# A change to a kernel

A Trainium2 kernel in raw Bass for eight cores. Each change is traced through the code before it is run; then its result is given, and at the end why.

## The inputs

From the reference program:

~~~python
kernel_name = 'mk_macaron_d1_jaxref_r8_aea259'
_drawn_inputs = setup_inputs
def setup_inputs(seed: int=0):
    np.random.seed(seed)
    _w = jnp.asarray
    def _L0_attn_setup():
        import jax, jax.numpy as jnp
        import numpy as np
        NUM_HEADS = 16
        key = jax.random.key(seed)
        ks = jax.random.split(key, 11)
        B, S, D = (4, 128, 128)
        M = 128
        hd = D // NUM_HEADS
        s = 0.02
        return {'x': jax.random.normal(ks[0], (B, S, D), jnp.float32), 'Wq': jax.random.normal(ks[1], (D, D), jnp.float32) * s, 'bq': jax.random.normal(ks[2], (D,), jnp.float32) * s, 'Wk': jax.random.normal(ks[3], (D, D), jnp.float32) * s, 'bk': jax.random.normal(ks[4], (D,), jnp.float32) * s, 'Wv': jax.random.normal(ks[5], (D, D), jnp.float32) * s, 'bv': jax.random.normal(ks[6], (D,), jnp.float32) * s, 'Wo': jax.random.normal(ks[7], (D, D), jnp.float32) * s, 'bo': jax.random.normal(ks[8], (D,), jnp.float32) * s, 'rel_k': jax.random.normal(ks[9], (2 * M + 1, hd), jnp.float32), 'rel_v': jax.random.normal(ks[10], (2 * M + 1, hd), jnp.float32)}
    _L0_attn_in = _L0_attn_setup()
    def _L0_ffn_setup():
        import jax, jax.numpy as jnp
        import numpy as np
        HIDDEN = 128
        INTER = 512
        key = jax.random.key(seed)
        k1, k2, k3, k4, k5 = jax.random.split(key, 5)
        hidden_states = jax.random.normal(k1, (4, 256, HIDDEN), dtype=jnp.float32)
        W1 = jax.random.normal(k2, (HIDDEN, INTER), dtype=jnp.float32) * (1.0 / np.sqrt(HIDDEN))
        b1 = jax.random.normal(k3, (INTER,), dtype=jnp.float32) * 0.02
        W2 = jax.random.normal(k4, (INTER, HIDDEN), dtype=jnp.float32) * (1.0 / np.sqrt(INTER))
        b2 = jax.random.normal(k5, (HIDDEN,), dtype=jnp.float32) * 0.02
        return {'hidden_states': hidden_states, 'W1': W1, 'b1': b1, 'W2': W2, 'b2': b2}
    _L0_ffn_in = _L0_ffn_setup()
    _d = {'L0_attn_x': _L0_attn_in['x'], 'L0_attn_Wq': _L0_attn_in['Wq'], 'L0_attn_bq': _L0_attn_in['bq'], 'L0_attn_Wk': _L0_attn_in['Wk'], 'L0_attn_bk': _L0_attn_in['bk'], 'L0_attn_Wv': _L0_attn_in['Wv'], 'L0_attn_bv': _L0_attn_in['bv'], 'L0_attn_Wo': _L0_attn_in['Wo'], 'L0_attn_bo': _L0_attn_in['bo'], 'L0_attn_rel_k': _L0_attn_in['rel_k'], 'L0_attn_rel_v': _L0_attn_in['rel_v'], 'L0_ffn_W1': _L0_ffn_in['W1'], 'L0_ffn_b1': _L0_ffn_in['b1'], 'L0_ffn_W2': _L0_ffn_in['W2'], 'L0_ffn_b2': _L0_ffn_in['b2']}
    _x0 = _d['L0_attn_x']
    _d['L0_attn_x'] = jax.random.normal(jax.random.fold_in(jax.random.key(seed), 1), (8, 512, 128), dtype=_x0.dtype)
    del _x0
    return _d
def setup_inputs(seed=0):
    import zlib
    import numpy as np
    out = dict(_drawn_inputs(seed))
    spreads = {}
    factors = {'L0_attn_Wq': 6.465,
     'L0_attn_bq': 8.0,
     'L0_attn_Wk': 8.0,
     'L0_attn_bk': 8.0,
     'L0_attn_Wv': 7.096,
     'L0_attn_bv': 8.0,
     'L0_attn_bo': 3.181,
     'L0_attn_rel_k': 5.117,
     'L0_ffn_b1': 5.104,
     'L0_ffn_b2': 3.433}
    for name, (base, spread) in spreads.items():
        noise = np.random.default_rng([zlib.crc32(name.encode()), seed]).standard_normal(out[name].shape)
        drawn = base * np.exp(spread * noise) if base else spread * noise
        out[name] = jnp.asarray(drawn.astype(out[name].dtype))
    for name, factor in factors.items():
        out[name] = (out[name] * factor).astype(out[name].dtype)
    return out
~~~

## The kernel

This version passes the check below. Parts that the changes do not touch are left out, as marked.

~~~python
from contextlib import ExitStack
import numpy as np
import concourse.bass as bass
from concourse import mybir
F32 = mybir.dt.float32
BF16 = mybir.dt.bfloat16
ALU = mybir.AluOpType
ACT = mybir.ActivationFunctionType
AX = mybir.AxisListType.X
CORES = 8
P = 128
S, D = 512, 128
H, HD = 16, 8
INTER = 512
REL = 128
NC = S // P
UQ = 32
UPG = P // UQ
UNITS = S // UQ
COLS = H * UQ
HALF_S = S // 2
EPS = 1e-5
SCALE = float(HD) ** -0.5
PAIRS = [(0, 0), (0, 1), (0, 2), (1, 0), (1, 1), (1, 2), (2, 0), (2, 1)]
PARTS = 3
NP = len(PAIRS)
Q_ROWS = [slice(0, 3), slice(3, 6), slice(6, 8)]
HALF = NP * HD
TR0, TRW = 512, 1024
NEARW = 2 * REL + 1
TV0 = 2 * P - 1
TVW = 3 * P
QUAD = 4
TILES = P // (QUAD * HD)
ROWQ = QUAD * TILES
SUM_ROW = 3 * HD
W_BUFS = 3
WARM_NORM, WARM_SPLIT, WARM_END = 3, 3, 2
def seat(h):
    return (h // 3, h % 3, 0) if h < 12 else (h - 12, 0, 1)
BY_QUADRANT = sorted(range(H), key=lambda h: (seat(h)[2], seat(h)[1], seat(h)[0]))
def small_constants():
    p = np.arange(P)
    ident = np.eye(P, dtype=np.float32)
# ... lines 45 to 67 left out
CW = small_constants().shape[1]
C_PART, C_OWN = P, P + PARTS
C_GATHER = C_OWN + 2 * QUAD
C_SEL = C_GATHER + 2 * (P + H)
SEL_K, SEL_R, SEL_N = 0, 6, 18
def build(nc, x, wqT, wkT, wvT, woT, bq, bk, bv, bo, relk_rows, relv_ext, w1, b1, w2, b2, cst, stk, out):
    with ExitStack() as ctx:
        def sb(name, shape, dt=F32):
            return ctx.enter_context(nc.sbuf_tensor(name, shape, dt))
        def ps(name, shape):
            return ctx.enter_context(nc.psum_tensor(name, shape, F32))
        def sem(name):
            return ctx.enter_context(nc.semaphore(name))
        stack_q = nc.dram_tensor("stack_q", (3, H, HD, NP, S), BF16).ap()
        w1_sb = sb("w1_sb", [P, INTER])
        w2_sb = sb("w2_sb", [P, NC, D])
        wq_sb, wk_sb, wv_sb, wo_sb = (sb(n, [P, D]) for n in ("wq_sb", "wk_sb", "wv_sb", "wo_sb"))
# ... lines 85 to 90 left out
        ident = cst_sb[:, 0:P]
# ... lines 92 to 100 left out
        x1 = sb("x1", [P, NC, D])
        xn3 = sb("xn3", [P, D])
        st4, mv4, rstd4 = sb("st4", [P, NC, 6]), sb("mv4", [P, NC, 2]), sb("rstd4", [P, NC])
# ... lines 104 to 116 left out
        mx = [sb(f"mx{i}", [P, COLS]) for i in range(2)]
        top = [sb(f"top{i}", [P, UPG]) for i in range(2)]
        mb = [sb(f"mb{i}", [P, COLS]) for i in range(2)]
        rown = sb("rown", [P, H, HALF])
        o_sb = sb("o_sb", [P, 2, P])
        rden, att, attT = sb("rden", [P, H]), sb("att", [P, P]), sb("attT", [P, P])
        xn4 = [w[0][:, 0, NC * i:NC * i + NC, :] for i in range(2)]
        xnT = [w[0][:, 1, 0:NC, :].rearrange("p m t -> p (m t)"), xn2T[:]]
        hT = w[0][:, 3].rearrange("p (i m) t -> p i (m t)", m=NC)
        def room(buf, sizes):
            flat, at = w[buf][:].rearrange("p c h q -> p (c h q)"), np.cumsum([0] + sizes)
            return [flat[:, int(a):int(z)] for a, z in zip(at, at[1:])]
        x_in, xb, relk_f, relk_rest, relk_mix, relk_part, kp, k_rest = room(
            1, [S, S, NEARW, NEARW, NEARW, NEARW, PARTS * S // 2, S])
        x_in, xb = (t.rearrange("p (c d) -> p c d", c=NC) for t in (x_in, xb))
# ... lines 132 to 135 left out
        ps_s = ps("ps_s", [P, NC * COLS])
        ps_x = ps("ps_x", [P, 4 * 512])
        ps_m = ps_x[:, 0:512]
        ps_r = ps_x[:, 512:1024]
        def ps_o(G):
            return ps_x[:, 1024:1536] if G < NC - 1 else ps_s[:, 3 * COLS:4 * COLS]
        def post(G, i, n=P):
            if G == NC - 1:
                bank = (ps_s[:, 2 * COLS:3 * COLS], ps_s[:, 0:COLS], ps_s[:, COLS:2 * COLS], ps_m)[i]
                return bank[:, 0:n]
            return ps_x[:, 1536 + P * i:1536 + P * i + n]
        x_loaded, cst_loaded, up_loaded, down_loaded = sem("x_loaded"), sem("cst_loaded"), sem("up_loaded"), sem("down_loaded")
        qkv_loaded, stk_loaded, relk_loaded = sem("qkv_loaded"), sem("stk_loaded"), sem("relk_loaded")
        late_loaded, tv_loaded = sem("late_loaded"), sem("tv_loaded")
        zeros_set, halves_set, zeroed, qeo_zeroed = sem("zeros_set"), sem("halves_set"), sem("zeroed"), sem("qeo_zeroed")
        ones_set, seats_set = sem("ones_set"), sem("seats_set")
        stats, var_made, rstds, xn_made = sem("stats"), sem("var_made"), sem("rstds"), sem("xn_made")
        transposed, xnT_made = sem("transposed"), sem("xnT_made")
        up_done, relu_done, down_done = sem("up_done"), sem("relu_done"), sem("down_done")
        half_made, xb_made, x1_made, x1_biased = sem("half_made"), sem("xb_made"), sem("x1_made"), sem("x1_biased")
        q_done, k_done, later_q_done, v_done = sem("q_done"), sem("k_done"), sem("later_q_done"), sem("v_done")
        k_part, q_part = [[sem(f"{n}_part{i}") for i in range(PARTS)] for n in "kq"]
        k_left, q_left, later_q, later_q_left = sem("k_left"), sem("q_left"), sem("later_q"), sem("later_q_left")
        q_low, even_odd = sem("q_low"), [sem("even_odd1"), sem("even_odd2")]
        tr_step = sem("tr_step")
# ... lines 161 to 180 left out
        x_t = x.rearrange("(t p) d -> p t d", p=P)
# ... lines 182 to 189 left out
        N_LATE = len(late_loads) + NC
        def at_least(e, s, n):
            if n > 0:
                e.wait_ge(s, n)
        def lay_values(n):
            src, dst = ps_o(0).rearrange("p (c h d) -> p c h d", c=NC, d=HD), (v_pad, v_far)[n]
            for place in range(4):
                lo, hi, step = (place, 12, 3) if place < 3 else (12, H, 1)
                c0 = HD * (place % 3)
                yield dst[:, :, lo:hi:step, c0:c0 + HD], src[:, :, lo:hi:step, :]
        LAST_HALVES = [slice(NC // 2, NC), slice(0, NC // 2)]
        CHUNK_HALVES = [((0, 1), (2, 3))] * (NC - 1) + [((2, 3), (0, 1))]
        LATER = [slice(P, 2 * P), slice(2 * P, S)]
        N_STORED = 16 * 3 * PARTS
# ... lines 204 to 211 left out
        K_SHARE = [4, 6]
        def cast_keys(copy, share, hf):
            pairs = (slice(0, K_SHARE[hf]), slice(K_SHARE[hf], H // 2))[share]
            bank = (ps_s, ps_x)[hf].rearrange("p (a s) -> p a s", s=HALF_S)
            return copy(k2[:, pairs, HALF_S * hf:HALF_S * (hf + 1)], bank[:, pairs])
        def load_queries(sp, g, pause=False):
            q = slice(P * g, P * g + P)
            for hp in range(2):
                rows = slice(HALF * hp, HALF * hp + HALF)
                if pause and hp:
                    sp.wait_ge(scored, NC * (UPG * (g - 1) + 1) + 2)
                sp.dma_start(qh[rows, g % 2].rearrange("r (a hp) q -> r hp a q", hp=2)[:, hp],
                             stack_q[0].rearrange("(a hp) d c s -> hp (d c) a s", hp=2)[hp][:, :, q]
                             ).then_inc(q_ready[g], 16)
                if pause:
                    sp.wait_ge(scored, NC * (UPG * (g - 1) + hp) + NC)
                sp.dma_start(qq[rows, g % 2], stack_q[1 + hp].rearrange("h d c s -> (d c) h s")[:, :, q]
                             ).then_inc(q_ready[g], 16)
        block = ctx.enter_context(nc.Block())
        @block.sync
        def _(sp):
            sp.dma_start(x_in, x_t).then_inc(x_loaded, 16)
            for loads, loaded in ((cst_loads, cst_loaded), (up_loads, up_loaded), (relk_loads, relk_loaded), (down_loads, down_loaded),
                                  ([(stk_f, stk)], stk_loaded), (qkv_loads, qkv_loaded), (tv_loads, tv_loaded), (late_loads, late_loaded)):
                for dst, src in loads:
                    sp.dma_start(dst, src).then_inc(loaded, 16)
            for c in range(NC):
                sp.dma_start(relv_far[:, c, :],
                             bass.AP(relv_ext.tensor, c // 2 * 2 * TV0 * HD, [[0, P], [1, HD]])).then_inc(late_loaded, 16)
            for n, cols in enumerate(LATER):
                for i, pairs in enumerate(Q_ROWS):
                    sp.wait_ge(even_odd[n], 2 * (i + 1))
                    for k, src in enumerate((qp, qe, qo)):
                        sp.dma_start(stack_q[k].rearrange("h d c s -> (h d) c s")[:, pairs, cols],
                                     src[:, i:i + 1, cols].to_broadcast([P, len(range(NP)[pairs]), cols.stop - cols.start])
                                     ).then_inc(q_stored, 16)
                if n == 0:
                    sp.wait_ge(q_stored, N_STORED)
                    load_queries(sp, 1)
            sp.wait_ge(q_stored, 2 * N_STORED)
            for g in range(2, NC):
                sp.wait_ge(scored, NC * UPG * (g - 1))
                load_queries(sp, g, pause=g == NC - 1)
            for G in range(NC):
                sp.wait_ge(fin_made, G + 1)
                sp.dma_start(out_t[G], out_sb[G][:]).then_inc(out_stored, 16)
            sp.wait_ge(out_stored, 16 * NC)
        @block.tensor
        def _(pe):
            def transpose_half(i, hf):
                for m in (2 * hf, 2 * hf + 1):
                    pe.wait_ge(xn_made, NC * i + m + 1)
                    bank = ps_s[:, HALF_S * hf:HALF_S * hf + HALF_S] if i else ps_x[:, 512 * hf:512 * hf + HALF_S]
                    mm = pe.transpose(bank[:, P * (m % 2):P * (m % 2) + P], xn4[i][:, m, :], ident)
                mm.then_inc(transposed, 1)
            def warm(n, bank):
                for _ in range(n):
                    pe.matmul(bank, zeros[:, 0:P], zeros[:], start=True, stop=True)
            def stack_queries(i):
                pe.wait_ge(q_part[i], 1)
                for beta in range(4):
                    for b in range(4):
                        mm = pe.matmul(ps_x[:, 512 * b + P * beta:512 * b + P * beta + P],
                                       stk_bf[32 * b:32 * b + 32, SEL_R + PARTS * beta + i, :], qp[32 * b:32 * b + 32, i, 0:P],
                                       start=(i == 0 and beta == 0), stop=(i == PARTS - 1 and beta == 3), skip_group_check=True)
                if i == PARTS - 1:
                    mm.then_inc(q_stacked, 1)
            def stack_keys(hf):
                for i in range(PARTS):
                    pe.wait_ge(k_part[i], hf + 1)
                    for al in range(2):
                        for b in range(4):
                            mm = pe.matmul((ps_s, ps_x)[hf][:, 512 * b + HALF_S * al:512 * b + HALF_S * (al + 1)],
                                           stk_bf[32 * b:32 * b + 32, SEL_K + PARTS * al + i, :],
                                           kp[32 * b:32 * b + 32, i, HALF_S * hf:HALF_S * (hf + 1)],
                                           start=(i == 0 and al == 0), stop=(i == PARTS - 1 and al == 1), skip_group_check=True)
                mm.then_inc(k_stacked, 1)
            def project_later_queries():
                pe.matmul(ps_r[:, 0:HALF_S], wq_sb[:], xnT[1][:, HALF_S:S], start=True, stop=True).then_inc(later_q_done, 1)
            def project_value_bias():
                pe.wait_ge(late_loaded, 16 * N_LATE)
                pe.matmul(ps_s[:, S:S + P], bv_sb[:].to_broadcast([P, P]), wo_sb[:],
                          start=True, stop=True).then_inc(bias_row_done, 1)
            def project_values():
                for c in range(NC):
                    mm = pe.matmul(ps_o(0)[:, P * c:P * c + P], xnT[1][:, P * c:P * c + P], wv_sb[:], start=True, stop=True)
                mm.then_inc(v_done, 1)
# ... lines 299 to 322 left out
            def turn(u):
                pe.wait_ge(maxed, u + 1)
                at_least(pe, max_copied, u)
                for b in range(UPG):
                    mm = pe.transpose(ps_m[:, P * b:P * b + P], mx[u % 2][:, P * b:P * b + P], ident)
                mm.then_inc(max_turned, 1)
            def spread_max(u):
                pe.wait_ge(top_made, u + 1)
                for b in range(UPG):
                    mm = pe.transpose(ps_m[:, P * b:P * b + P], top[u % 2][:, b:b + 1].to_broadcast([P, P]), ident)
                mm.then_inc(max_known, 1)
# ... lines 334 to 391 left out
            def turn_attention(G):
                pe.wait_ge(att_made, G + 1)
                pe.transpose(post(G, 2), att[:], ident).then_inc(att_turned, 1)
            def project(G):
                pe.wait_ge(attT_made, G + 1)
                pe.matmul(post(G, 0), attT[:], wo_sb[:], start=True, stop=True).then_inc(projected, 1)
            def transpose_x2(G):
                pe.wait_ge(xn3_made, G + 1)
                pe.transpose(post(G, 0), xn3[:], ident).then_inc(x2_transposed, 1)
            def up(G):
                pe.wait_ge(xn3T_made, G + 1)
                for i in range(NC):
                    mm = pe.matmul(post(G, i), w1_sb[:, P * i:P * i + P], xn3T[:], start=True, stop=True)
                    if i == NC - 1 or G == NC - 1:
                        mm.then_inc(x2_up_done, 1)
# ... lines 407 to 410 left out
                    if G == NC - 1:
                        pe.wait_ge((h3_made, h3_last)[i % 2], (G + 1, 1)[i % 2] + i // 2)
                    mm = pe.matmul(post(G, 0), h3T[G % 2][:, i, :], w2_sb[:, i, :], start=(i == 0), stop=(i == NC - 1))
                mm.then_inc(x2_down_done, 1)
            pe.wait_ge(zeros_set, 1)
            def first_up(hf, half):
                for i in (2 * half, 2 * half + 1):
                    mm = pe.matmul(ps_s[:, HALF_S * (NC * hf + i):HALF_S * (NC * hf + i + 1)], w1_sb[:, P * i:P * i + P],
                                   xnT[0][:, HALF_S * hf:HALF_S * (hf + 1)], start=True, stop=True)
                mm.then_inc(up_done, 1)
            def first_down(hf):
                pe.wait_ge(relu_done, hf + 1)
                for m in (2 * hf, 2 * hf + 1):
                    for i in range(NC):
                        mm = pe.matmul(ps_x[:, 512 * (2 + hf) + P * (m % 2):512 * (2 + hf) + P * (m % 2) + P],
                                       hT[:, i, P * m:P * m + P], w2_sb[:, i, :], start=(i == 0), stop=(i == NC - 1))
                mm.then_inc(down_done, 1)
            def project_keys(hf):
                pe.matmul(ps_s[:, S * (2 + hf):S * (2 + hf) + HALF_S], wk_sb[:],
                          xnT[1][:, HALF_S * hf:HALF_S * (hf + 1)], start=True, stop=True).then_inc(k_done, 1)
            pe.wait_ge(cst_loaded, 16)
            transpose_half(0, 0)
            pe.wait_ge(up_loaded, 16 * len(up_loads))
            pe.wait_ge(xnT_made, 1)
            first_up(0, 0)
            transpose_half(0, 1)
            first_up(0, 1)
            pe.wait_ge(xnT_made, 2)
            first_up(1, 0)
            pe.wait_ge(down_loaded, 16 * len(down_loads))
            first_down(0)
            first_up(1, 1)
            first_down(1)
            pe.wait_ge(qkv_loaded, 16 * len(qkv_loads))
            transpose_half(1, 0)
            pe.wait_ge(xnT_made, 3)
            pe.matmul(ps_s[:, S:S + HALF_S], wq_sb[:], xnT[1][:, 0:HALF_S], start=True, stop=True).then_inc(q_done, 1)
            project_keys(0)
            pe.wait_ge(stk_loaded, 16)
            pe.wait_ge(x1_made, 2)
            stack_queries(0)
            warm(WARM_NORM, ps_s[:, 3 * S:4 * S])
            stack_queries(1)
            transpose_half(1, 1)
            stack_queries(2)
            pe.wait_ge(xnT_made, 4)
            project_keys(1)
            pe.wait_ge(q_left, 1)
            project_value_bias()
            warm(WARM_SPLIT, ps_s[:, 0:S])
            pe.wait_ge(k_left, 2)
            pe.wait_ge(bias_row_made, 1)
            stack_keys(0)
            pe.wait_ge(q_cast_act, 2)
            pe.wait_ge(q_cast_dve, 2)
            stack_keys(1)
            pe.wait_ge(tr_step, TR_STEPS)
            pe.wait_ge(k_cast_act, 1)
            pe.wait_ge(k_cast_dve, 1)
# ... lines 470 to 589 left out
            down(2)
            down(3)
        @block.scalar
        def _(act):
            def copy_half(i, hf):
                act.wait_ge(transposed, 2 * i + hf + 1)
                bank = ps_s[:, HALF_S * hf:HALF_S * hf + HALF_S] if i else ps_x[:, 512 * hf:512 * hf + HALF_S]
                act.copy(xnT[i][:, HALF_S * hf:HALF_S * (hf + 1)], bank).then_inc(xnT_made, 1)
            def evacuate(t, pair):
                g, j = divmod(t, UPG)
                if j == 0 and pair == 0:
                    at_least(act, w_read, g - W_BUFS + 1)
                    if g == 2:
                        act.wait_ge(q_stored, 2 * N_STORED)
                act.wait_ge(scored, NC * t + 2 * pair + 2)
                dst = w[g % W_BUFS][:, 2 * pair:2 * pair + 2, :, UQ * j:UQ * j + UQ].rearrange("p c h q -> p (c h) q")
                src = ps_s[:, 2 * COLS * pair:2 * COLS * (pair + 1)].rearrange("p (a q) -> p a q", q=UQ)
                act.copy(dst, src).then_inc(evacuated, 1)
            def exponent(u, chunks=slice(0, NC)):
                g, j = divmod(u, UPG)
                second = int(chunks == LAST_HALVES[1])
# ... lines 611 to 613 left out
            def copy_max(u):
                act.wait_ge(max_known, u + 1)
                at_least(act, shifted, u - 1)
                act.copy(mb[u % 2][:], ps_m).then_inc(max_copied, 1)
            def copy_o(G):
                act.wait_ge(o_done, G + 1)
                at_least(act, compacted, G)
                act.copy(o_sb[:].rearrange("p r q -> p (r q)"), ps_o(G)[:, 0:2 * P]).then_inc(o_copied, 1)
            def copy_attention(G):
                act.wait_ge(att_turned, G + 1)
                at_least(act, projected, G)
                act.copy(attT[:], post(G, 2)).then_inc(attT_made, 1)
            def copy_x2(G):
                act.wait_ge(x2_transposed, G + 1)
                act.copy(xn3T[:], post(G, 0)).then_inc(xn3T_made, 1)
            def relu(G):
                act.wait_ge(x2_up_done, G + 1)
                for i in range(NC):
                    ins = act.activation(h3T[G % 2][:, i, :], post(G, i), ACT.Relu, bias=b1_sb[:, i:i + 1])
                ins.then_inc(h3_made, 1)
            def relu_last():
                for i in (0, 2):
                    act.wait_ge(x2_up_done, NC + i)
                    act.activation(h3T[(NC - 1) % 2][:, i, :], post(NC - 1, i), ACT.Relu,
                                   bias=b1_sb[:, i:i + 1]).then_inc(h3_made, 1)
            def first_relu(hf, half):
                act.wait_ge(up_done, 2 * hf + half + 1)
                for i in (2 * half, 2 * half + 1):
                    ins = act.activation(hT[:, i, HALF_S * hf:HALF_S * (hf + 1)],
                                         ps_s[:, HALF_S * (NC * hf + i):HALF_S * (NC * hf + i + 1)], ACT.Relu,
                                         bias=b1_sb[:, i:i + 1])
                if half == 1:
                    ins.then_inc(relu_done, 1)
            def table_edges(n):
                rows, a, z = slice(HALF * n, HALF * n + HALF), TR0 - REL + n, TR0 + REL + n
                act.copy(tr[rows, 0:a], tr[rows, a:a + 1].to_broadcast([HALF, a])).then_inc(tr_step, 1)
                act.copy(tr[rows, z + 1:TRW], tr[rows, z:z + 1].to_broadcast([HALF, TRW - z - 1])).then_inc(tr_step, 1)
            copy_half(0, 0)
            first_relu(0, 0)
            copy_half(0, 1)
            first_relu(0, 1)
            first_relu(1, 0)
            act.wait_ge(tr_step, 8)
            table_edges(0)
            first_relu(1, 1)
            table_edges(1)
            def upper_queries():
                act.wait_ge(q_done, 1)
                act.activation(qp[:, 0, 0:HALF_S], ps_s[:, S:S + HALF_S], ACT.Identity, bias=bq_sb[:, 0:1]).then_inc(q_part[0], 1)
            def middle_queries():
                act.wait_ge(q_left, 1)
                act.copy(qp[:, 1, 0:HALF_S], q_rest[:, 0:HALF_S]).then_inc(q_part[1], 1)
            def upper_keys(hf):
                act.wait_ge(k_done, hf + 1)
                act.activation(kp[:, 0, HALF_S * hf:HALF_S * (hf + 1)], ps_s[:, S * (2 + hf):S * (2 + hf) + HALF_S],
                               ACT.Identity, bias=bk_sb[:, 0:1]).then_inc(k_part[0], 1)
            def middle_keys(hf):
                cols = slice(HALF_S * hf, HALF_S * (hf + 1))
                act.wait_ge(k_left, hf + 1)
                act.copy(kp[:, 1, cols], k_rest[:, cols]).then_inc(k_part[1], 1)
            def query_cast(of_heads):
                act.wait_ge(q_stacked, 1)
                cast_queries(act.copy, 0, of_heads).then_inc(q_cast_act, 1)
            def key_cast(hf):
                act.wait_ge(k_stacked, hf + 1)
                cast_keys(act.copy, 0, hf).then_inc(k_cast_act, 1)
            def later_queries():
                act.wait_ge(later_q_done, 1)
                act.activation(q_rest[:, HALF_S:S], ps_r[:, 0:HALF_S], ACT.Identity, bias=bq_sb[:, 0:1]).then_inc(later_q, 1)
                act.wait_ge(later_q, 1)
                act.copy(qp[:, 0, HALF_S:S], q_rest[:, HALF_S:S]).then_inc(q_part[0], 1)
            def near_values():
                act.wait_ge(seats_set, 1)
                act.wait_ge(v_done, 1)
                for dst, src in lay_values(0):
                    act.copy(dst, src).then_inc(v_laid[0], 1)
            def later_middle():
                act.wait_ge(later_q_left, 1)
                act.copy(qp[:, 1, HALF_S:S], q_rest[:, HALF_S:S]).then_inc(q_part[1], 1)
            act.wait_ge(qkv_loaded, 16 * len(qkv_loads))
            copy_half(1, 0)
            upper_queries()
            upper_keys(0)
            middle_queries()
            copy_half(1, 1)
            middle_keys(0)
            act.wait_ge(zeroed, ZEROED)
            query_cast(True)
            upper_keys(1)
            act.wait_ge(bias_row_done, 1)
            act.copy(bias_row[:], ps_s[:, S:S + P]).then_inc(bias_row_made, 1)
            query_cast(False)
            middle_keys(1)
            key_cast(0)
            key_cast(1)
            evacuate(0, 0)
            evacuate(0, 1)
            evacuate(1, 0)
            later_queries()
# ... lines 713 to 788 left out
            copy_x2(2)
            relu(2)
            copy_x2(3)
            relu_last()
        @block.vector
        def _(dve):
            def moments(i, src, chunks):
                lo, hi = chunks[0], chunks[-1] + 1
                n0 = 2 * NC * i + 2 * lo
                for m in chunks:
                    dve.bn_stats(st4[:, m, :], src[:, m, :]).then_inc(stats, 1)
                for k, m in enumerate(chunks):
                    dve.wait_ge(stats, n0 + k + 1)
                    dve.bn_aggr(mv4[:, m, :], st4[:, m, :]).then_inc(stats, 1)
                dve.wait_ge(stats, n0 + 2 * len(chunks))
                dve.tensor_scalar(var4[:, lo:hi], mv4[:, lo:hi, 1], EPS, None, ALU.add).then_inc(var_made, 1)
            def normalise(i, src, chunks):
                dve.wait_ge(rstds, 2 * i + chunks[0] // 2 + 1)
                for m in chunks:
                    dve.tensor_scalar(xn4[i][:, m, :], src[:, m, :], mv4[:, m, 0:1], rstd4[:, m:m + 1],
                                      ALU.subtract, ALU.mult).then_inc(xn_made, 1)
            def first_residual(hf):
                dve.wait_ge(down_done, hf + 1)
                dve.wait_ge(xb_made, 1)
                dve.scalar_tensor_tensor(out=x1[:, 2 * hf:2 * hf + 2, :],
                                         in0=ps_x[:, 512 * (2 + hf):512 * (2 + hf) + HALF_S].rearrange("p (m d) -> p m d", m=2),
                                         scalar=0.5, in1=xb[:, 2 * hf:2 * hf + 2, :],
                                         op0=ALU.mult, op1=ALU.add).then_inc(x1_made, 1)
            def left_queries():
                dve.wait_ge(q_part[0], 1)
                dve.scalar_tensor_tensor(out=q_rest[:, 0:HALF_S], in0=ps_s[:, S:S + HALF_S], scalar=bq_sb[:, 0:1],
                                         in1=qp[:, 0, 0:HALF_S], op0=ALU.add, op1=ALU.subtract).then_inc(q_left, 1)
            def left_keys(hf):
                cols = slice(HALF_S * hf, HALF_S * (hf + 1))
                dve.wait_ge(k_part[0], hf + 1)
                dve.scalar_tensor_tensor(out=k_rest[:, cols], in0=ps_s[:, S * (2 + hf):S * (2 + hf) + HALF_S],
                                         scalar=bk_sb[:, 0:1], in1=kp[:, 0, cols],
                                         op0=ALU.add, op1=ALU.subtract).then_inc(k_left, 1)
            def lower_queries():
                dve.wait_ge(q_part[1], 1)
                dve.tensor_tensor(qp[:, 2, 0:P], q_rest[:, 0:P], qp[:, 1, 0:P], ALU.subtract).then_inc(q_part[2], 1)
            def lower_keys():
                dve.wait_ge(k_part[1], 1)
                dve.tensor_tensor(kp[:, 2, 0:HALF_S], k_rest[:, 0:HALF_S], kp[:, 1, 0:HALF_S], ALU.subtract).then_inc(k_part[2], 1)
            def query_cast(of_heads):
                dve.wait_ge(q_stacked, 1)
                cast_queries(dve.tensor_copy, 1, of_heads).then_inc(q_cast_dve, 1)
            def key_cast(hf):
                dve.wait_ge(k_stacked, hf + 1)
                cast_keys(dve.tensor_copy, 1, hf).then_inc(k_cast_dve, 1)
# ... lines 839 to 867 left out
            def unit_max(t):
                dve.wait_ge(mtmp_made, t + 2)
                at_least(dve, max_turned, t - 1)
                dve.tensor_tensor(mx[t % 2][:], mtmp[:, 0].rearrange("p h q -> p (h q)"),
                                  mtmp[:, 1].rearrange("p h q -> p (h q)"), ALU.max).then_inc(maxed, 1)
            def top_of(u):
                dve.wait_ge(max_turned, u + 1)
                at_least(dve, max_known, u - 1)
                dve.reduce_max(top[u % 2][:], ps_m.rearrange("p (b k) -> p b k", b=UPG), axis=AX).then_inc(top_made, 1)
# ... lines 877 to 883 left out
            def invert_sums(G):
                dve.wait_ge(compacted, G + 1)
                at_least(dve, att_made, G)
                dve.reciprocal(rden[:], post(G, 0, P + H)[:, P:P + H]).then_inc(rden_made, 1)
# ... lines 888 to 893 left out
            def second_residual(G):
                dve.wait_ge(projected, G + 1)
                dve.wait_ge(x1_biased, 1)
                dve.tensor_tensor(x2[G][:], post(G, 0), x1[:, G, :], ALU.add).then_inc(x2_made, 1)
            def second_moments(G):
# ... lines 899 to 902 left out
                dve.wait_ge(x2_stats, 2 * G + 2)
                dve.tensor_scalar(var[:], mv[:, 1:2], EPS, None, ALU.add).then_inc(x2_var, 1)
            def second_norm(G):
                dve.wait_ge(x2_rstd, G + 1)
                at_least(dve, x2_transposed, G)
                dve.tensor_scalar(xn3[:], x2[G][:], mv[:, 0:1], rstd[:, 0:1],
                                  ALU.subtract, ALU.mult).then_inc(xn3_made, 1)
            def finish(G):
                dve.wait_ge(x2_down_done, G + 1)
                dve.wait_ge(x2_biased, G + 1)
                dve.scalar_tensor_tensor(out=out_sb[G][:], in0=post(G, 0), scalar=0.5, in1=x2[G][:],
                                         op0=ALU.mult, op1=ALU.add).then_inc(fin_made, 1)
            dve.memset(zeros[:], 0.0).then_inc(zeros_set, 1)
            dve.memset(qh[:, 0].rearrange("p h q -> p (h q)").bitcast(F32), 0.0).then_inc(zeroed, 1)
            dve.memset(qq[:, 0].rearrange("p h q -> p (h q)").bitcast(F32), 0.0).then_inc(zeroed, 1)
            dve.wait_ge(x_loaded, 16)
            halves = [range(0, 2), range(2, 4)]
            for half in halves:
                moments(0, x_in, half)
            for half in halves:
                normalise(0, x_in, half)
            dve.wait_ge(cst_loaded, 16)
            dve.wait_ge(relk_loaded, 16)
            dve.tensor_copy(relk_part, relk_f).then_inc(tr_step, 1)
            dve.wait_ge(tr_step, 1)
            dve.tensor_tensor(relk_rest, relk_f, relk_part, ALU.subtract).then_inc(tr_step, 1)
            dve.tensor_scalar(relk_mix, relk_part, part[:, 0:1], None, ALU.mult).then_inc(tr_step, 1)
            dve.wait_ge(tr_step, 3)
            dve.tensor_copy(relk_part, relk_rest).then_inc(tr_step, 1)
            dve.wait_ge(tr_step, 4)
            dve.tensor_tensor(relk_rest, relk_rest, relk_part, ALU.subtract).then_inc(tr_step, 1)
            dve.scalar_tensor_tensor(out=relk_mix, in0=relk_part, scalar=part[:, 1:2], in1=relk_mix,
                                     op0=ALU.mult, op1=ALU.add).then_inc(tr_step, 1)
            dve.wait_ge(tr_step, 6)
            for n in range(2):
                rows, j0 = slice(HALF * n, HALF * n + HALF), TR0 - REL + n
                dve.scalar_tensor_tensor(out=tr[rows, j0:j0 + NEARW], in0=relk_rest[rows], scalar=part[rows, 2:3],
                                         in1=relk_mix[rows], op0=ALU.mult, op1=ALU.add).then_inc(tr_step, 1)
            first_residual(0)
            dve.wait_ge(x1_made, 1)
            moments(1, x1, halves[0])
            normalise(1, x1, halves[0])
            first_residual(1)
            dve.wait_ge(x1_made, 2)
            moments(1, x1, halves[1])
            dve.wait_ge(qkv_loaded, 16 * len(qkv_loads))
            left_queries()
            normalise(1, x1, halves[1])
            lower_queries()
            left_keys(0)
            query_cast(True)
            lower_keys()
            left_keys(1)
            query_cast(False)
            key_cast(0)
            key_cast(1)
            def bias_x1():
                dve.wait_ge(bias_summed, 1)
                dve.tensor_tensor(x1[:], x1[:], bo_sb[:].unsqueeze(1).to_broadcast([P, NC, D]), ALU.add).then_inc(x1_biased, 1)
            def relu_rest():
                for i in (1, 3):
                    dve.wait_ge(x2_up_done, NC + i)
                    dve.tensor_scalar(h3T[(NC - 1) % 2][:, i, :], post(NC - 1, i), b1_sb[:, i:i + 1], 0.0, ALU.add,
                                      ALU.max).then_inc(h3_last, 1)
# ... lines 967 to 1063 left out
        def _(pool):
            def root(norm, lo, hi):
                pool.wait_ge(var_made, norm)
                pool.tensor_tensor(rstd4[:, lo:hi], var4[:, lo:hi], minus_half[:, lo:hi], ALU.pow).then_inc(rstds, 1)
            def later_block(n):
                cols = LATER[n]
                for i in range(PARTS):
                    pool.wait_ge(q_part[i] if i < 2 else q_low, n + 1)
                    for k, dst in enumerate((qe, qo)):
                        pool.tensor_copy(dst[:, i, cols].rearrange("p (s two) -> p s two", two=2)[:, :, k],
                                         qp[:, i, cols].rearrange("p (s two) -> p s two", two=2)[:, :, k]
                                         ).then_inc(even_odd[n], 1)
                    if i == 1:
                        pool.tensor_tensor(qp[:, 2, cols], q_rest[:, cols], qp[:, 1, cols], ALU.subtract).then_inc(q_low, 1)
            pool.memset(minus_half[:], -0.5).then_inc(halves_set, 1)
            pool.memset(v_pad[:], 0.0).then_inc(ones_set, 1)
            pool.memset(v_far[:], 0.0).then_inc(ones_set, 1)
            pool.wait_ge(halves_set, 1)
            for hf in range(2):
                root(1 + hf, 2 * hf, 2 * hf + 2)
            pool.wait_ge(xn_made, NC)
            pool.memset(qh[:, 1].rearrange("p h q -> p (h q)").bitcast(F32), 0.0).then_inc(zeroed, 1)
            pool.wait_ge(down_loaded, 16 * len(down_loads))
            pool.tensor_scalar(b2_half[:], b2_sb[:], 0.5, None, ALU.mult).then_inc(half_made, 1)
            pool.wait_ge(half_made, 1)
            pool.wait_ge(x_loaded, 16)
            pool.tensor_tensor(xb, x_in, b2_half[:].unsqueeze(1).to_broadcast([P, NC, D]),
                               ALU.add).then_inc(xb_made, 1)
            pool.wait_ge(ones_set, 2)
            for dst in (v_pad, v_far):
                for place in range(4):
                    lo, hi, step = (place, 12, 3) if place < 3 else (12, H, 1)
                    c1 = SUM_ROW + place % 3
                    ins = pool.memset(dst[:, :, lo:hi:step, c1:c1 + 1], 1.0)
            ins.then_inc(seats_set, 1)
            for dst in (qe, qo):
                pool.memset(dst.rearrange("p i s -> p (i s)").bitcast(F32), 0.0).then_inc(qeo_zeroed, 1)
# ... lines 1101 to 1110 left out
            def later_left():
                pool.wait_ge(later_q, 1)
                pool.wait_ge(q_part[0], 2)
                pool.tensor_tensor(q_rest[:, HALF_S:S], q_rest[:, HALF_S:S], qp[:, 0, HALF_S:S],
                                   ALU.subtract).then_inc(later_q_left, 1)
            def root_x2(G):
                pool.wait_ge(x2_var, G + 1)
                pool.tensor_tensor(rstd[:], var[:], minus_half[:, 0:1], ALU.pow).then_inc(x2_rstd, 1)
            def bias_x2(G):
                pool.wait_ge(xn3_made, G + 1)
                pool.tensor_tensor(x2[G][:], x2[G][:], b2_half[:], ALU.add).then_inc(x2_biased, 1)
# ... lines 1122 to 1131 left out
TR_STEPS = 12
ZEROED = 3
def kernel(**inputs):
# ... lines 1135 to 1137 left out
    def rows(v):
        return np.broadcast_to(v, (P, v.shape[0]))
# ... lines 1140 to 1150 left out
    args = [nc.dram_tensor(k, v.shape, mybir.dt.from_np(v.dtype), kind="ExternalInput").ap()
            for k, v in maps[0].items()]
    out = nc.dram_tensor("out", (S, D), F32, kind="ExternalOutput").ap()
# ... lines 1154 to 1157 left out
~~~

## The check

Each version is built for the chip and then run in the instruction-level simulator with its race detector on. The run must end, and the outputs must be finite and agree with the reference within bounds. A version can fail by a data race, a semaphore race, a deadlock, NaN or inf, wrong values, a read of memory that it has not written, or a refusal by the build. The simulator fills memory that was never written with NaN and refuses most reads of bytes that still belong to an earlier tile. The race detector takes semaphore waits and drains, with what follows from them, as order. Queue order serves between TensorE's matmuls and transposes, except in the row-tile case below; on another engine it does not order a compute instruction's write after an earlier compute instruction's read, whatever the distance. It also counts as data races, when nothing orders them, two engines on one PSUM bank and 32-partition quadrant, reads included; two matmuls from different row tiles of one tiling mode into one bank and quadrant; and two Pool instructions in which different Q7 cores both read or both write the same 16 partitions, the cores being counted from each operand's start partition. A wait on an engine's compute instruction covers its earlier compute instructions. Most reads of SBUF or PSUM bytes last written under another tensor's name are refused, padding included.

## Change 1, to the kernel above

~~~diff
--- before.py
+++ after.py
@@ -35,7 +35,7 @@
 ROWQ = QUAD * TILES
 SUM_ROW = 3 * HD
 W_BUFS = 3
-WARM_NORM, WARM_SPLIT, WARM_END = 3, 3, 2
+WARM_NORM, WARM_SPLIT, WARM_END = (2, 3), 4, 2
 def seat(h):
     return (h // 3, h % 3, 0) if h < 12 else (h - 12, 0, 1)
 BY_QUADRANT = sorted(range(H), key=lambda h: (seat(h)[2], seat(h)[1], seat(h)[0]))
@@ -120,7 +120,7 @@
         rown = sb("rown", [P, H, HALF])
         o_sb = sb("o_sb", [P, 2, P])
         rden, att, attT = sb("rden", [P, H]), sb("att", [P, P]), sb("attT", [P, P])
-        xn4 = [w[0][:, 0, NC * i:NC * i + NC, :] for i in range(2)]
+        xc4 = [w[0][:, 0, NC * i:NC * i + NC, :] for i in range(2)]
         xnT = [w[0][:, 1, 0:NC, :].rearrange("p m t -> p (m t)"), xn2T[:]]
         hT = w[0][:, 3].rearrange("p (i m) t -> p i (m t)", m=NC)
         def room(buf, sizes):
@@ -139,18 +139,24 @@
         ps_r = ps_x[:, 512:1024]
         def ps_o(G):
             return ps_x[:, 1024:1536] if G < NC - 1 else ps_s[:, 3 * COLS:4 * COLS]
+        def norm_banks(i, hf):
+            if i == 0:
+                return ps_x[:, 512 * hf:512 * hf + HALF_S], ps_x[:, 512 * (2 + hf):512 * (2 + hf) + HALF_S]
+            return ps_s[:, HALF_S * hf:HALF_S * (hf + 1)], ps_s[:, S * (1 + 2 * hf):S * (1 + 2 * hf) + HALF_S]
         def post(G, i, n=P):
             if G == NC - 1:
                 bank = (ps_s[:, 2 * COLS:3 * COLS], ps_s[:, 0:COLS], ps_s[:, COLS:2 * COLS], ps_m)[i]
                 return bank[:, 0:n]
             return ps_x[:, 1536 + P * i:1536 + P * i + n]
-        x_loaded, cst_loaded, up_loaded, down_loaded = sem("x_loaded"), sem("cst_loaded"), sem("up_loaded"), sem("down_loaded")
+        x_loaded = [sem("x_loaded0"), sem("x_loaded1")]
+        cst_loaded, up_loaded, down_loaded = sem("cst_loaded"), sem("up_loaded"), sem("down_loaded")
         qkv_loaded, stk_loaded, relk_loaded = sem("qkv_loaded"), sem("stk_loaded"), sem("relk_loaded")
         late_loaded, tv_loaded = sem("late_loaded"), sem("tv_loaded")
         zeros_set, halves_set, zeroed, qeo_zeroed = sem("zeros_set"), sem("halves_set"), sem("zeroed"), sem("qeo_zeroed")
         ones_set, seats_set = sem("ones_set"), sem("seats_set")
-        stats, var_made, rstds, xn_made = sem("stats"), sem("var_made"), sem("rstds"), sem("xn_made")
-        transposed, xnT_made = sem("transposed"), sem("xnT_made")
+        stats, var_made, rstds, xc_made = sem("stats"), sem("var_made"), sem("rstds"), sem("xc_made")
+        transposed, xcT_made = sem("transposed"), sem("xcT_made")
+        rstd_known, xnT_made = sem("rstd_known"), sem("xnT_made")
         up_done, relu_done, down_done = sem("up_done"), sem("relu_done"), sem("down_done")
         half_made, xb_made, x1_made, x1_biased = sem("half_made"), sem("xb_made"), sem("x1_made"), sem("x1_biased")
         q_done, k_done, later_q_done, v_done = sem("q_done"), sem("k_done"), sem("later_q_done"), sem("v_done")
@@ -230,7 +236,8 @@
         block = ctx.enter_context(nc.Block())
         @block.sync
         def _(sp):
-            sp.dma_start(x_in, x_t).then_inc(x_loaded, 16)
+            for hf in range(2):
+                sp.dma_start(x_in[:, 2 * hf:2 * hf + 2], x_t[:, 2 * hf:2 * hf + 2]).then_inc(x_loaded[hf], 16)
             for loads, loaded in ((cst_loads, cst_loaded), (up_loads, up_loaded), (relk_loads, relk_loaded), (down_loads, down_loaded),
                                   ([(stk_f, stk)], stk_loaded), (qkv_loads, qkv_loaded), (tv_loads, tv_loaded), (late_loads, late_loaded)):
                 for dst, src in loads:
@@ -260,10 +267,15 @@
         def _(pe):
             def transpose_half(i, hf):
                 for m in (2 * hf, 2 * hf + 1):
-                    pe.wait_ge(xn_made, NC * i + m + 1)
-                    bank = ps_s[:, HALF_S * hf:HALF_S * hf + HALF_S] if i else ps_x[:, 512 * hf:512 * hf + HALF_S]
-                    mm = pe.transpose(bank[:, P * (m % 2):P * (m % 2) + P], xn4[i][:, m, :], ident)
+                    pe.wait_ge(xc_made, NC * i + m + 1)
+                    mm = pe.transpose(norm_banks(i, hf)[0][:, P * (m % 2):P * (m % 2) + P], xc4[i][:, m, :], ident)
                 mm.then_inc(transposed, 1)
+            def spread_root(i, hf):
+                pe.wait_ge(rstds, 2 * i + hf + 1)
+                for m in (2 * hf, 2 * hf + 1):
+                    mm = pe.transpose(norm_banks(i, hf)[1][:, P * (m % 2):P * (m % 2) + P],
+                                      rstd4[:, m:m + 1].to_broadcast([P, P]), ident)
+                mm.then_inc(rstd_known, 1)
             def warm(n, bank):
                 for _ in range(n):
                     pe.matmul(bank, zeros[:, 0:P], zeros[:], start=True, stop=True)
@@ -414,6 +426,7 @@
                 mm.then_inc(x2_down_done, 1)
             pe.wait_ge(zeros_set, 1)
             def first_up(hf, half):
+                pe.wait_ge(xnT_made, hf + 1)
                 for i in (2 * half, 2 * half + 1):
                     mm = pe.matmul(ps_s[:, HALF_S * (NC * hf + i):HALF_S * (NC * hf + i + 1)], w1_sb[:, P * i:P * i + P],
                                    xnT[0][:, HALF_S * hf:HALF_S * (hf + 1)], start=True, stop=True)
@@ -425,40 +438,45 @@
                         mm = pe.matmul(ps_x[:, 512 * (2 + hf) + P * (m % 2):512 * (2 + hf) + P * (m % 2) + P],
                                        hT[:, i, P * m:P * m + P], w2_sb[:, i, :], start=(i == 0), stop=(i == NC - 1))
                 mm.then_inc(down_done, 1)
+            def project_first_queries():
+                pe.wait_ge(xnT_made, 3)
+                pe.matmul(ps_s[:, S:S + HALF_S], wq_sb[:], xnT[1][:, 0:HALF_S], start=True, stop=True).then_inc(q_done, 1)
             def project_keys(hf):
+                pe.wait_ge(xnT_made, 2 + hf + 1)
                 pe.matmul(ps_s[:, S * (2 + hf):S * (2 + hf) + HALF_S], wk_sb[:],
                           xnT[1][:, HALF_S * hf:HALF_S * (hf + 1)], start=True, stop=True).then_inc(k_done, 1)
             pe.wait_ge(cst_loaded, 16)
             transpose_half(0, 0)
+            spread_root(0, 0)
             pe.wait_ge(up_loaded, 16 * len(up_loads))
-            pe.wait_ge(xnT_made, 1)
             first_up(0, 0)
             transpose_half(0, 1)
+            spread_root(0, 1)
             first_up(0, 1)
-            pe.wait_ge(xnT_made, 2)
             first_up(1, 0)
+            first_up(1, 1)
             pe.wait_ge(down_loaded, 16 * len(down_loads))
             first_down(0)
-            first_up(1, 1)
             first_down(1)
             pe.wait_ge(qkv_loaded, 16 * len(qkv_loads))
+            warm(WARM_NORM[0], ps_x[:, 0:S])
             transpose_half(1, 0)
-            pe.wait_ge(xnT_made, 3)
-            pe.matmul(ps_s[:, S:S + HALF_S], wq_sb[:], xnT[1][:, 0:HALF_S], start=True, stop=True).then_inc(q_done, 1)
+            spread_root(1, 0)
+            warm(WARM_NORM[1], ps_x[:, 0:S])
+            project_first_queries()
             project_keys(0)
+            transpose_half(1, 1)
+            spread_root(1, 1)
             pe.wait_ge(stk_loaded, 16)
             pe.wait_ge(x1_made, 2)
             stack_queries(0)
-            warm(WARM_NORM, ps_s[:, 3 * S:4 * S])
             stack_queries(1)
-            transpose_half(1, 1)
+            project_keys(1)
             stack_queries(2)
-            pe.wait_ge(xnT_made, 4)
-            project_keys(1)
             pe.wait_ge(q_left, 1)
+            pe.wait_ge(k_left, 2)
             project_value_bias()
             warm(WARM_SPLIT, ps_s[:, 0:S])
-            pe.wait_ge(k_left, 2)
             pe.wait_ge(bias_row_made, 1)
             stack_keys(0)
             pe.wait_ge(q_cast_act, 2)
@@ -593,8 +611,7 @@
         def _(act):
             def copy_half(i, hf):
                 act.wait_ge(transposed, 2 * i + hf + 1)
-                bank = ps_s[:, HALF_S * hf:HALF_S * hf + HALF_S] if i else ps_x[:, 512 * hf:512 * hf + HALF_S]
-                act.copy(xnT[i][:, HALF_S * hf:HALF_S * (hf + 1)], bank).then_inc(xnT_made, 1)
+                act.copy(xnT[i][:, HALF_S * hf:HALF_S * (hf + 1)], norm_banks(i, hf)[0]).then_inc(xcT_made, 1)
             def evacuate(t, pair):
                 g, j = divmod(t, UPG)
                 if j == 0 and pair == 0:
@@ -636,27 +653,20 @@
                     act.wait_ge(x2_up_done, NC + i)
                     act.activation(h3T[(NC - 1) % 2][:, i, :], post(NC - 1, i), ACT.Relu,
                                    bias=b1_sb[:, i:i + 1]).then_inc(h3_made, 1)
-            def first_relu(hf, half):
-                act.wait_ge(up_done, 2 * hf + half + 1)
-                for i in (2 * half, 2 * half + 1):
+            for hf in range(2):
+                copy_half(0, hf)
+            for hf in range(2):
+                for i in range(NC):
+                    act.wait_ge(up_done, 2 * hf + i // 2 + 1)
                     ins = act.activation(hT[:, i, HALF_S * hf:HALF_S * (hf + 1)],
                                          ps_s[:, HALF_S * (NC * hf + i):HALF_S * (NC * hf + i + 1)], ACT.Relu,
                                          bias=b1_sb[:, i:i + 1])
-                if half == 1:
-                    ins.then_inc(relu_done, 1)
-            def table_edges(n):
+                ins.then_inc(relu_done, 1)
+            act.wait_ge(tr_step, 8)
+            for n in range(2):
                 rows, a, z = slice(HALF * n, HALF * n + HALF), TR0 - REL + n, TR0 + REL + n
                 act.copy(tr[rows, 0:a], tr[rows, a:a + 1].to_broadcast([HALF, a])).then_inc(tr_step, 1)
                 act.copy(tr[rows, z + 1:TRW], tr[rows, z:z + 1].to_broadcast([HALF, TRW - z - 1])).then_inc(tr_step, 1)
-            copy_half(0, 0)
-            first_relu(0, 0)
-            copy_half(0, 1)
-            first_relu(0, 1)
-            first_relu(1, 0)
-            act.wait_ge(tr_step, 8)
-            table_edges(0)
-            first_relu(1, 1)
-            table_edges(1)
             def upper_queries():
                 act.wait_ge(q_done, 1)
                 act.activation(qp[:, 0, 0:HALF_S], ps_s[:, S:S + HALF_S], ACT.Identity, bias=bq_sb[:, 0:1]).then_inc(q_part[0], 1)
@@ -694,16 +704,16 @@
             copy_half(1, 0)
             upper_queries()
             upper_keys(0)
+            copy_half(1, 1)
             middle_queries()
-            copy_half(1, 1)
             middle_keys(0)
+            upper_keys(1)
             act.wait_ge(zeroed, ZEROED)
             query_cast(True)
-            upper_keys(1)
             act.wait_ge(bias_row_done, 1)
             act.copy(bias_row[:], ps_s[:, S:S + P]).then_inc(bias_row_made, 1)
+            middle_keys(1)
             query_cast(False)
-            middle_keys(1)
             key_cast(0)
             key_cast(1)
             evacuate(0, 0)
@@ -792,21 +802,25 @@
             relu_last()
         @block.vector
         def _(dve):
-            def moments(i, src, chunks):
+            def token_stats(i, src, chunks):
+                for m in chunks:
+                    dve.bn_stats(st4[:, m, :], src[:, m, :]).then_inc(stats, 1)
+            def moments(i, chunks):
                 lo, hi = chunks[0], chunks[-1] + 1
                 n0 = 2 * NC * i + 2 * lo
-                for m in chunks:
-                    dve.bn_stats(st4[:, m, :], src[:, m, :]).then_inc(stats, 1)
                 for k, m in enumerate(chunks):
                     dve.wait_ge(stats, n0 + k + 1)
                     dve.bn_aggr(mv4[:, m, :], st4[:, m, :]).then_inc(stats, 1)
                 dve.wait_ge(stats, n0 + 2 * len(chunks))
                 dve.tensor_scalar(var4[:, lo:hi], mv4[:, lo:hi, 1], EPS, None, ALU.add).then_inc(var_made, 1)
-            def normalise(i, src, chunks):
-                dve.wait_ge(rstds, 2 * i + chunks[0] // 2 + 1)
+            def centre(i, src, chunks):
                 for m in chunks:
-                    dve.tensor_scalar(xn4[i][:, m, :], src[:, m, :], mv4[:, m, 0:1], rstd4[:, m:m + 1],
-                                      ALU.subtract, ALU.mult).then_inc(xn_made, 1)
+                    dve.tensor_scalar(xc4[i][:, m, :], src[:, m, :], mv4[:, m, 0:1], None, ALU.subtract).then_inc(xc_made, 1)
+            def normalise(i, hf):
+                dve.wait_ge(xcT_made, 2 * i + hf + 1)
+                dve.wait_ge(rstd_known, 2 * i + hf + 1)
+                cols = xnT[i][:, HALF_S * hf:HALF_S * (hf + 1)]
+                dve.tensor_tensor(cols, cols, norm_banks(i, hf)[1], ALU.mult).then_inc(xnT_made, 1)
             def first_residual(hf):
                 dve.wait_ge(down_done, hf + 1)
                 dve.wait_ge(xb_made, 1)
@@ -915,12 +929,14 @@
             dve.memset(zeros[:], 0.0).then_inc(zeros_set, 1)
             dve.memset(qh[:, 0].rearrange("p h q -> p (h q)").bitcast(F32), 0.0).then_inc(zeroed, 1)
             dve.memset(qq[:, 0].rearrange("p h q -> p (h q)").bitcast(F32), 0.0).then_inc(zeroed, 1)
-            dve.wait_ge(x_loaded, 16)
             halves = [range(0, 2), range(2, 4)]
-            for half in halves:
-                moments(0, x_in, half)
-            for half in halves:
-                normalise(0, x_in, half)
+            for hf in range(2):
+                dve.wait_ge(x_loaded[hf], 16)
+                token_stats(0, x_in, halves[hf])
+                moments(0, halves[hf])
+                centre(0, x_in, halves[hf])
+            for hf in range(2):
+                normalise(0, hf)
             dve.wait_ge(cst_loaded, 16)
             dve.wait_ge(relk_loaded, 16)
             dve.tensor_copy(relk_part, relk_f).then_inc(tr_step, 1)
@@ -940,19 +956,23 @@
                                          in1=relk_mix[rows], op0=ALU.mult, op1=ALU.add).then_inc(tr_step, 1)
             first_residual(0)
             dve.wait_ge(x1_made, 1)
-            moments(1, x1, halves[0])
-            normalise(1, x1, halves[0])
+            token_stats(1, x1, halves[0])
+            moments(1, halves[0])
+            centre(1, x1, halves[0])
             first_residual(1)
             dve.wait_ge(x1_made, 2)
-            moments(1, x1, halves[1])
+            token_stats(1, x1, halves[1])
+            normalise(1, 0)
+            moments(1, halves[1])
+            centre(1, x1, halves[1])
             dve.wait_ge(qkv_loaded, 16 * len(qkv_loads))
             left_queries()
-            normalise(1, x1, halves[1])
+            normalise(1, 1)
+            left_keys(0)
             lower_queries()
-            left_keys(0)
-            query_cast(True)
             lower_keys()
             left_keys(1)
+            query_cast(True)
             query_cast(False)
             key_cast(0)
             key_cast(1)
@@ -1081,12 +1101,12 @@
             pool.wait_ge(halves_set, 1)
             for hf in range(2):
                 root(1 + hf, 2 * hf, 2 * hf + 2)
-            pool.wait_ge(xn_made, NC)
             pool.memset(qh[:, 1].rearrange("p h q -> p (h q)").bitcast(F32), 0.0).then_inc(zeroed, 1)
             pool.wait_ge(down_loaded, 16 * len(down_loads))
             pool.tensor_scalar(b2_half[:], b2_sb[:], 0.5, None, ALU.mult).then_inc(half_made, 1)
             pool.wait_ge(half_made, 1)
-            pool.wait_ge(x_loaded, 16)
+            for loaded in x_loaded:
+                pool.wait_ge(loaded, 16)
             pool.tensor_tensor(xb, x_in, b2_half[:].unsqueeze(1).to_broadcast([P, NC, D]),
                                ALU.add).then_inc(xb_made, 1)
             pool.wait_ge(ones_set, 2)
~~~

### Trace

1. The diff, hunk by hunk.
 - `WARM_NORM` becomes `(2, 3)` and `WARM_SPLIT` becomes 4.
 - `xn4` becomes `xc4` over the same bytes of `w[0]`.
 - `norm_banks` is added. With the `ps_s` banks called s0..s3 and the `ps_x` banks x0..x3, round 0 gives data x0/x1 and roots x2/x3. Round 1 gives data in the two halves of s0 and roots in s1/s3.
 - `x_loaded` becomes two semaphores. `xc_made`, `xcT_made` and `rstd_known` are new. `xnT_made` moves to the vector engine.
 - SP loads x in two halves.
 - PE gains `spread_root`, moves waits into `first_up` and the projections, and reorders the start.
 - ACT runs both copies, then eight relus, then the table edges; its key and query steps are reordered.
 - DVE centres only, and multiplies by the root after the transpose; its tail is reordered.
 - Pool loses `wait_ge(xn_made, NC)` and waits for both x semaphores.

2. Loads. `x_in[:, 0:2]` and `x_in[:, 2:4]` each have their own semaphore. DVE waits `x_loaded[hf]` at 16 before `token_stats(0, x_in, halves[hf])`, and Pool waits both before `xb`. No count mixes two transfers, so the split is covered.

3. Do the `stats` numbers still fit?
 - Round 0, half 0: stats 1, 2; waits 1, 2; aggregates 3, 4; wait 4.
 - Round 0, half 1: n0=4, stats 5, 6, aggregates 7, 8.
 - Round 1, half 0: n0=8, values 9..12.
 - Round 1, half 1: stats 13, 14, then `normalise(1, 0)`, then `moments` with n0=12, which waits 13, 14 and 16.
 `centre` reads `mv4` after the wait for n0+4. The counts agree.

4. Is the arithmetic the same? `spread_root` transposes `rstd4[:, m:m+1].to_broadcast([P, P])`, so every output row holds the root of token t in column t. `xnT` is [feature, token], so `cols * root` scales each token's column. It has the same form as `spread_max`. The `tensor_tensor` takes one PSUM input and one SBUF input, both from partition 0. The PSUM page of the Trainium skill allows VectorE one PSUM tensor input, so the operand is legal. Exact in-place output reads each element before writing it.

5. Round 0 banks. PE writes x0, then x2 after `rstds` 1. ACT reads x0 (`xcT_made` 1). DVE reads x2 after `rstd_known` 1 and gives `xnT_made` 1. `first_up(0, 0)` waits for that and writes s0. Then x1 and x3 follow, with `rstds` 2. `first_up(0, 1)` writes s1 while ACT may read s0, which is another bank. `first_up(1, *)` waits `xnT_made` 2 and writes s2 and s3. `up_done` runs 1..4; ACT waits 1,1,2,2,3,3,4,4. `first_down(0)` overwrites x2, whose DVE read finished before `xnT_made` 1; x3 is the same with 2.

6. Could round 0 stall? DVE centres both halves before `normalise(0, 0)`, needing only DMA. PE's transpose needs `xc_made` 2, and Pool's roots need `var_made` 1 and 2, so `xnT_made` 1 arrives. ACT's second copy needs `transposed` 2, which PE issues after `first_up(0, 0)`. ACT's `tr_step` 8 comes after all relus, and DVE reaches eight steps before `first_residual(0)`. No cycle appears.

7. Reuse of `rstd4`, `var4` and `mv4`. The round-1 root overwrites `rstd4[:, 0:2]`, which PE read in `spread_root(0, 0)`. It waits `var_made` 3, reached through `x1_made` 1 and `down_done` 1, a PE completion after that read. The same chain, with PE's `rstds` waits, covers Pool's read of `var4`. For `mv4`, `xc_made` waits on PE cover the centre reads. All ordered.

8. Round 1 banks on PE. `warm(2, ps_x[:, 0:S])` writes x0, whose reader (ACT copy 0) finished through `xnT_made` 1. DVE reads only x2/x3 in the residuals. `transpose_half(1, 0)` writes s0 and `spread_root(1, 0)` writes s1; their relu readers are covered by `relu_done` 2 in `first_down(1)`. `project_first_queries` rewrites s1 only after `xnT_made` 3, past DVE's root read. Keys go to s2. `transpose_half(1, 1)` writes s0 again: ACT's copy of half 0 gave `xcT_made` 3 before `xnT_made` 3. `spread_root(1, 1)` writes s3, free since `relu_done` 2.

9. s3 next: `project_keys(1)` waits `xnT_made` 4, after DVE's read of s3. `stack_queries(0)` waits `x1_made` 2 before touching x2/x3. Row group b writes only bank b, so row tiles do not meet in a bank. Inserting `project_keys(1)` between passes 1 and 2 touches s3, leaving the x accumulation bits alone; both warms of x0 precede pass 0, whose `start` clears the bank.

10. Does the new order deadlock? DVE: `normalise(1, 0)` needs ACT copy 3 and PE root 3, both fed by the earlier centre and moments. `left_queries` needs ACT `upper_queries`, from `q_done`. ACT's `copy_half(1, 1)` needs `xc_made` 8, which DVE issues before `left_queries`. `normalise(1, 1)` then needs `xcT_made` 4 and `rstd_known` 4. ACT `middle_queries` feeds PE's pass 1, then `k_done` 2. DVE `left_keys(0)`, `lower_queries`, `lower_keys` need ACT `upper_keys(0)`, `middle_queries`, `middle_keys(0)`, all before `upper_keys(1)`. `left_keys(1)` gives `k_left` 2. PE's earlier wait for it comes after `stack_queries(2)`, whose inputs do not need it. Each wait is met. Pool's round-1 roots are left out.

11. s1 and s0 after that: `project_value_bias` waits `q_left` 1, covering ACT and DVE reads of s1. `warm(4, ps_s[:, 0:S])` follows `xnT_made` 4, past ACT's last s0 read. `stack_keys(0)` has `k_left` 2 and `bias_row_made` 1, covering s1, s2 and s3. `stack_keys(1)` still waits both query casts at 2.

12. Do the moved casts collide? Formerly DVE's `query_cast(False)` followed `left_keys(1)`, hence ACT's `upper_keys(1)`, which came after ACT's `query_cast(True)`. Now `upper_keys(1)` precedes ACT's first cast, so DVE's second cast may overlap it. This matters only if the split of banks and quadrants between the two engines changes with `of_heads`. `cast_queries` is left out. The opposite pair, ACT's False against DVE's True, was already unordered, so a split by share with fixed banks is consistent, but the printed lines do not settle it.

13. Pool's removed wait: the next instruction is `memset` of `qh[:, 1]`. DVE clears `qh[:, 0]` with no wait at the start. `qh`'s declaration is left out; nothing printed aliases it with the x or norm buffers, and `x_in` is separately waited. `zeroed` still totals 3. The wait looks like pacing of the shared port.

14. Weighing. No printed line gives a race, cycle or wrong value. The riskiest new access is DVE's root read in s1/s3 and x2/x3 beside PE's rewrites, closed by the `xnT_made` waits inside `first_up`, `project_first_queries` and `project_keys`. The residual doubt is the bank split of `cast_queries`, which would give a data race. The forecast is a pass.

Verdict before the run: it passes the check (chance of passing: 81 in 100).

### Result

The version passed the check. It also gave the right result on a Trainium2 chip.

## Why change 1 passed

A near version failed with a data race:

~~~text
PsumBankConflict: PSUM bank conflict (core 0): PE WRITE(ps_x) and the earlier Activation READ(ps_x) both use PSUM bank 4, partitions 0-31, and nothing orders them: the earlier instruction is Activation instruction #1 and engine PE is only synchronized with Activation instructions through #0.
Prior Instruction I-2549 : ACT TensorCopy wait:S[transposed]>=1 out=[dt.float32@weights0_set+2048:[[8192, 128], [1, 256]]] in=[dt.float32@ps_x_set:[[2048, 128], [1, 256]]]  update:S[xcT_made]++1
[cut]
~~~

From that version to this one:

~~~diff
--- before.py
+++ after.py
@@ -36,5 +36,5 @@
 SUM_ROW = 3 * HD
 W_BUFS = 3
-WARM_NORM, WARM_SPLIT, WARM_END = (2, 3, 1), 4, 2
+WARM_NORM, WARM_SPLIT, WARM_END = (2, 3), 4, 2
 def seat(h):
     return (h // 3, h % 3, 0) if h < 12 else (h - 12, 0, 1)
@@ -142,6 +142,6 @@
         def norm_banks(i, hf):
             if i == 0:
-                return ps_x[:, 512 * hf:512 * hf + HALF_S], ps_x[:, 512 * hf + HALF_S:512 * (hf + 1)]
-            return ps_s[:, HALF_S * hf:HALF_S * (hf + 1)], ps_s[:, S * (hf + 1) + HALF_S:S * (hf + 2)]
+                return ps_x[:, 512 * hf:512 * hf + HALF_S], ps_x[:, 512 * (2 + hf):512 * (2 + hf) + HALF_S]
+            return ps_s[:, HALF_S * hf:HALF_S * (hf + 1)], ps_s[:, S * (1 + 2 * hf):S * (1 + 2 * hf) + HALF_S]
         def post(G, i, n=P):
             if G == NC - 1:
@@ -471,5 +471,4 @@
             pe.wait_ge(x1_made, 2)
             stack_queries(0)
-            warm(WARM_NORM[2], ps_s[:, 3 * S:4 * S])
             stack_queries(1)
             project_keys(1)
~~~

The place most easily broken is PE writing a root while ACT may still be copying the centred transpose. `spread_root` waits only for `rstds`, so nothing orders it after ACT's read of the centred transpose. In this version `norm_banks(0, hf)` puts the data in banks 0 and 1 of `ps_x` and the roots in its banks 2 and 3. The copy and the root write therefore never share a bank.

The near version returned `ps_x[:, 512 * hf + HALF_S:512 * (hf + 1)]` for the root, the other half of the data's bank. Its message names a PE write and Activation instruction #1 reading `ps_x`. The reader waits `transposed` at 1 and increments `xcT_made`, so it is `copy_half(0, 0)`. The message does not print the PE instruction, but the code leaves only `spread_root(0, 0)`: PE's later writes to that bank follow the wait for `xnT_made` 1 in `first_up`, and DVE gives that count only after `xcT_made` 1.

The round 1 roots moved too: half 1's went from bank 2 of `ps_s`, where ACT reads the first keys, to bank 3, free since `relu_done` 2. The removed warm of bank 3 after `stack_queries(0)` had to go with that move, since nothing would order it after DVE's read of the root there. That second near conflict is not run on its own.

The rule is in the check's text and on the PSUM page: two engines on one bank and quadrant need an order, even at disjoint columns. Later rewrites of root banks follow DVE's reads through the `xnT_made` waits.

The trace in hindsight. Step 5 decided it: it placed ACT's copy on x0 and the root on x2, and steps 8 and 9 did the same for `ps_s`. Step 14 ranked DVE's root reads as riskiest, while the near version's fault was PE's root write against ACT's copy, which step 5 covered only by laying out the banks. Step 7 ("It waits `var_made` 3") and step 10 rest on Pool's left-out round 1 roots. Step 12 rests on the unseen `cast_queries`, and step 13 ("looks like pacing") is a guess. The simulator pass settles that the checker finds no race in these; the chip result was right as well.

To carry over. When a new TensorE write waits only for its own input, list which engine may still be reading that PSUM bank, by bank and quadrant and not by column, and require another bank or quadrant, or an order such as a semaphore wait.
